# A change to a kernel

A Trainium2 kernel in raw Bass. Each change is traced through the code before it is run; then its result is given, and at the end why.

## The inputs

From the reference program:

~~~python
kernel_name = 'mk_lm_tower_d1_tok_ids768_r4_43e9fb'
~~~

The reference program's inputs, by name, type and shape:

~~~text
x: int32 [64, 128]
L0_tok_weight: float32 [50257, 192]
L0_attn_gate1: float32 []
L0_attn_in_proj_w: float32 [1030, 192]
L0_attn_conv_w: float32 [640, 4]
L0_attn_conv_b: float32 [640]
L0_attn_dt_bias: float32 [6]
L0_attn_A_log: float32 [6]
L0_attn_D: float32 [6]
L0_attn_norm_w: float32 [384]
L0_attn_out_proj_w: float32 [192, 384]
L0_ffn_Wsc: float32 [192, 4]
L0_ffn_bsc: float32 [4]
L0_ffn_W1c: float32 [4, 192, 768]
L0_ffn_b1c: float32 [4, 768]
L0_ffn_W2c: float32 [4, 768, 192]
L0_ffn_b2c: float32 [4, 192]
L0_ffn_Wsu: float32 [192, 4]
L0_ffn_bsu: float32 [4]
L0_ffn_W1u: float32 [4, 192, 768]
L0_ffn_b1u: float32 [4, 768]
L0_ffn_W2u: float32 [4, 768, 192]
L0_ffn_b2u: float32 [4, 192]
~~~

## The kernel

This version passes the check below. Parts that the changes do not touch are left out, as marked.

~~~python
from contextlib import ExitStack
import concourse.bass as bass
from concourse import mybir
F32 = mybir.dt.float32
I32 = mybir.dt.int32
BF16 = mybir.dt.bfloat16
ALU = mybir.AluOpType
ACT = mybir.ActivationFunctionType
AX = mybir.AxisListType
ds = bass.ds
P = 128
SEQS, L = 64, 128
NT = SEQS * L
D = 192
DB = D - P
GS = 4
NG = SEQS // GS
GL = GS * L
INNER, STATE, TAPS, HD = 384, 128, 4, 64
HEADS = INNER // HD
XBC = INNER + 2 * STATE
XT, ZT = XBC // P, INNER // P
PROJ = 2 * INNER + 2 * STATE + HEADS
F = 768
FC = F // P
FH = F // 2
NE = 4
CAP = NT // NE
LIST = NT
NLIST = NE * LIST + P
DUMMY = NT
UT = 4
TL = UT * P
TT = (NT // TL + NE, (NT - CAP) // TL + NE)
TS = NT // TL
BITS = 28
SEARCH = BITS // UT
LISTING = SEARCH + 2
CREDIT = 1
MAGIC = 12582912.0
QMAX, QEPS, LNEPS = 127.0, 1e-8, 1e-5
NO_SLOT = 40000.0
STEPS = dict(quant=4, clip=4, tap=10, dt0=1, soft=12, ssd=4, h1=2, pick1=2, pick2=11, find=6)
def wait(eng, sem, value):
    if not (isinstance(value, int) and value <= 0):
        eng.wait_ge(sem, value)
def wait_apart(eng, sem, value, marks):
    if not (isinstance(value, int) and value <= 0):
        eng.wait_ge(sem, value)
        if not isinstance(value, int):
            eng.sem_inc(marks, 1)
class Chain:
    def __init__(self, eng, sem, turn, steps):
        self.eng, self.sem, self.base, self.steps, self.n = eng, sem, turn * steps, steps, 0
    def __call__(self, ins, marks=None):
        self.n += 1
        ins.then_inc(self.sem, 1)
        if marks is None:
            self.eng.wait_ge(self.sem, self.base + self.n)
        else:
            wait_apart(self.eng, self.sem, self.base + self.n, marks)
    def end(self):
        assert self.n == self.steps, (self.n, self.steps)
def stages(i, u):
    it = 4 * i + u
    return [it - k if not isinstance(it, int) or 0 <= it - k < NG else None for k in range(5)]
def earlier(i, u, k):
    return 2 * i + (u - k) // 2
def pipeline(eng, body):
    for u in range(4):
        body(0, u)
    with eng.Fori(1, NG // 4) as i:
        for u in range(4):
            body(i, u)
    for u in range(4):
        body(NG // 4, u)
def build(nc, A, out):
    with ExitStack() as ctx:
        def sb(name, shape, dt=F32, c=ctx):
            return c.enter_context(nc.sbuf_tensor(name, shape, dt))
        def sem(name):
            return ctx.enter_context(nc.semaphore(name))
        def bank(name):
            return ctx.enter_context(nc.psum_tensor(name, [P, 512], F32))
        hr_dram = nc.dram_tensor("hr_dram", [NT + P, 2 * D], F32, kind="Internal").ap()
        list_c = nc.dram_tensor("list_c", [NLIST, 1], I32, kind="Internal").ap()
        list_u = nc.dram_tensor("list_u", [NLIST, 1], I32, kind="Internal").ap()
        out_rows = out.rearrange("b l c -> (b l) c")
# ... lines 89 to 103 left out
        w1a = sb("w1a", [P, NE * F])
        w1b = sb("w1b", [P, NE * FH])
        w2s = sb("w2s", [P, NE * FC * D])
        b1s, b2s = sb("b1s", [P, NE * FC]), sb("b2s", [P, NE * D])
        turn_of = [sb(f"turn_of{m}", [1, 2, TT[m]], I32) for m in range(2)]
        turns_e = [sb(f"turns_e{m}", [1, 2, NE], I32) for m in range(2)]
        turns_n = [sb(f"turns_n{m}", [1, 1], I32) for m in range(2)]
        lst = sb("lst", [1, 4, NE])
        trow = sb("trow", [1, 4, TT[0]])
        slot_u = sb("slot_u", [P, SEQS], I32)
        iota = sb("iota", [1, TT[0]])
        base_e = sb("base_e", [1, NE])
        a = ctx.enter_context(ExitStack())
        win_a, win_b = sb("win_a", [P, PROJ], c=a), sb("win_b", [DB, PROJ], c=a)
# ... lines 118 to 156 left out
        w1a_u = sb("w1a_u", [P, NE * F])
        w1b_u = sb("w1b_u", [P, NE * FH])
        w2s_u = sb("w2s_u", [P, NE * FC * D])
# ... lines 160 to 167 left out
        ids = sb("ids", [P, UT, 1], I32)
        xg = sb("xg", [P, UT, 2 * D])
        og = sb("og", [P, UT, D])
        fx_a, fx_b = sb("fx_a", [P, 2, P]), sb("fx_b", [P, 2, P])
        NC = NE * SEQS + NE
        cnt_a, cnt_b, ones_b, lt_b = (sb(n, [P, w], BF16) for n, w in (("cnt_a", NC), ("cnt_b", NC), ("ones_b", P), ("lt_b", P)))
        ht = sb("ht", [P, 2, F])
# ... lines 175 to 177 left out
        hid, outp = ((mm0, mm1), (sg0, sg1)), (cx, yb)
        DTC, SQC, RTC, PFC, OUTC = 0, 32, 64, 96, 128
# ... lines 180 to 204 left out
        marks_dve, marks_pe, marks_pool, marks_act, marks_sp = (
            sem(f"marks_{n}") for n in ("dve", "pe", "pool", "act", "sp"))
# ... lines 207 to 210 left out
        n_w = 16 * (5 + NE)
        def of_both(name):
            return [sem(f"{name}{m}") for m in range(2)]
        f_t, f_x, f_m1, f_ge, f_m2, f_r, f_o = (of_both(n) for n in (
            "tile_transposed", "tile_x", "tile_hidden_product", "tile_gelu", "tile_out_product", "tile_rest", "tile_out"))
        f_id, f_g, f_s = ([[sem(f"{n}{m}_{u}") for u in range(UT)] for m in range(2)]
                          for n in ("tile_ids", "tile_gathered", "tile_scattered"))
        s_first = sem("first_mixture_done")
        def turn(i, body):
            for u in range(UT):
                body(i, u, i * UT + u)
        def turns(eng, m, body, start=1):
            n = 1 + eng.value_load(turns_n[m][0:1, 0:1], min_val=0, max_val=TT[m] - 1)
            with eng.Fori(start, TT[m]) as i:
                with eng.If(i < n):
                    turn(i, body)
            return n
        def load_experts(eng, to, names, done):
            w1a_, w1b_, w2_, b1_, b2_ = to
            w1, w2, b1, b2 = (A[n] for n in names)
            eng.dma_start(w1a_[:, :].rearrange("p (e f) -> p e f", e=NE), w1[:, 0:P, :].rearrange("e p f -> p e f")).then_inc(done, 16)
            for n in range(2):
                eng.dma_start(w1b_[n * DB:(n + 1) * DB, :].rearrange("p (e f) -> p e f", e=NE),
                              w1[:, P:D, n * FH:(n + 1) * FH].rearrange("e p f -> p e f")).then_inc(done, 16)
            eng.dma_start(b1_[:, :], b1).then_inc(done, 16)
            for e in range(NE):
                eng.dma_start(w2_[:, e * FC * D:(e + 1) * FC * D].rearrange("p (c n) -> p c n", c=FC),
                             w2[e].rearrange("(c p) n -> p c n", p=P)).then_inc(done, 16)
            eng.dma_start(b2_[:, :], b2).then_inc(done, 16)
        def experts_sp(sp, m):
            sp.wait_ge(s_tab, m + 1)
            if m == 0:
                sp.wait_ge(s_fill, 48)
                for p in range(2):
                    sp.wait_ge(s_sc[p], 64 * (NG // 2))
            else:
                for p in range(2):
                    sp.wait_ge(s_su[p], 64 * (NG // 2))
                sp.wait_ge(s_first, 1)
            lists = (list_c, list_u)[m]
            def body(i, u, t):
                row = sp.value_load(turn_of[m][0:1, 0, ds(i, 1)], min_val=0, max_val=NLIST - TL)
                wait_apart(sp, f_s[m][u], 16 * i, marks_sp)
                sp.dma_start(ids[:, u, :], lists[ds(row + u * P, P), :]).then_inc(f_id[m][u], 16)
            turn(0, body)
            turns(sp, m, body)
        @block.sync
        def _(sp):
            for dst_, src in (
                (xids[:, 0:SEQS], A["x_t"]), (win_a[:, :], A["w_in"][0:P, :]), (win_b[:, :], A["w_in"][P:D, :]),
# ... lines 261 to 267 left out
            ):
                sp.dma_start(dst_, src).then_inc(s_wa, 16)
            sp.wait_ge(s_const, 1)
            for lst_ in (list_c, list_u):
                sp.dma_start(lst_.rearrange("(p n) o -> p (n o)", p=P), fill[:, :]).then_inc(s_fill, 16)
            sp.dma_start(hr_dram[NT:NT + P, :], zrow[:, :]).then_inc(s_fill, 16)
            load_experts(sp, (w1a, w1b, w2s, b1s, b2s), ("w1c", "w2c", "b1c", "b2c"), s_wc)
            def body(i, u):
                g = stages(i, u)[3]
                if g is not None:
                    sp.wait_ge(s_xn2, g + 1)
                    sp.dma_start(hr_by_seq[:, ds(GS * g, GS), :], hr[:, (u + 1) % 2, :, :]).then_inc(s_st[(u + 1) % 2], 16)
            pipeline(sp, body)
            experts_sp(sp, 0)
            experts_sp(sp, 1)
        @block.gpsimd
        def _(pool):
            chain = [0]
            def link(ins):
                chain[0] += 1
                ins.then_inc(c_pool, 1)
                pool.wait_ge(c_pool, chain[0])
# ... lines 290 to 307 left out
            def gather(g, u):
                p = u % 2
                wait_apart(pool, s_ve, g - 1, marks_pool)
                nc.gpsimd.tensor_copy(gidx[:, p, :], xids[:, ds(GS * g, GS)]).then_inc(s_idx, 1)
                wait_apart(pool, s_idx, g + 1, marks_pool)
                for j in range(GS):
                    nc.gpsimd.indirect_dma_start(
                        out=gath[:, p, j, :], out_offset=None, in_=A["table"][:, :],
                        in_offset=bass.IndirectOffsetOnAxis(ap=gidx[:, p, j:j + 1], axis=0)).then_inc(s_gath[p], 16)
            def body(i, u):
                g1, g2, g3, g4, g5 = stages(i, u)
                def seg_left(g, p, j):
                    wait_apart(pool, s_dt, g + 1, marks_pool)
                    wait_apart(pool, s_sg, GS * g + j - 1, marks_pool)
                    nc.gpsimd.tensor_tensor(seg_l[:, j % 2, :, :], le[:, :].unsqueeze(1).broadcast_to([P, HEADS, P]),
                                            dta[:, p, j, :].unsqueeze(2).broadcast_to([P, HEADS, P]),
                                            ALU.mult).then_inc(s_sl, 1)
                def gate_y(j):
                    if g3 is None:
                        return
                    p, js = u % 2, slice(j * L, (j + 1) * L)
                    if j == 0:
                        wait_apart(pool, s_z, g3 + 1, marks_pool)
                        wait_apart(pool, s_zc, ZT * (g3 + 1), marks_pool)
                    wait_apart(pool, s_yd, GS * g3 + j + 1, marks_pool)
                    nc.gpsimd.tensor_tensor(ybuf[:, p, :, js], ybuf[:, p, :, js], zs[:, p, :, js], ALU.mult).then_inc(s_y2, 1)
# ... lines 334 to 341 left out
                if g4 is not None:
                    wait_apart(pool, s_ms, g4 + 1, marks_pool)
                    nc.gpsimd.tensor_tensor(rs[:, :], ms[:, :], neghalf[:, :], ALU.pow).then_inc(s_rs, 1)
                if g3 is not None:
                    seg_left(g3, u % 2, 3)
                if g1 is not None:
                    wait_apart(pool, s_ve, g1 + 1, marks_pool)
                    nc.gpsimd.tensor_tensor(rstd1[:, u % 2, :], ve1[:, u % 2, :], neghalf[:, :], ALU.pow).then_inc(s_rstd, 1)
                    wait_apart(pool, s_rstd, g1 + 1, marks_pool)
                    wait_apart(pool, s_tr1, 2 * g1, marks_pool)
                    for j in range(GS):
                        last = nc.gpsimd.tensor_scalar(xn[:, j, :], h0[:, j, :], mv1[:, j, 0:1],
# ... lines 354 to 358 left out
                if g1 is not None:
                    wait_apart(pool, s_xn, g1 + 1, marks_pool)
                    wait_apart(pool, s_h1, 2 * (g1 - 3), marks_pool)
                    nc.gpsimd.tensor_tensor(hx[:, u % 4, :, :], h0[:, :, :], xn[:, :, :], ALU.add).then_inc(s_hx, 1)
                if g2 is not None:
                    seg_left(g2, (u + 1) % 2, 0)
                gate_y(2)
                if g4 is not None:
                    wait_apart(pool, s_ve2, g4 + 1, marks_pool)
                    nc.gpsimd.tensor_tensor(rstd2[:, :], ve2[:, :], neghalf[:, :], ALU.pow).then_inc(s_rstd2, 1)
                    wait_apart(pool, s_rstd2, g4 + 1, marks_pool)
                    nc.gpsimd.tensor_tensor(nm2[:, :], mv2[:, :, 0], rstd2[:, :], ALU.mult).then_inc(s_nm2, 1)
                    wait_apart(pool, s_nm2, g4 + 1, marks_pool)
                    nc.gpsimd.tensor_scalar(nm2[:, :], nm2[:, :], -1.0, 1.0, ALU.mult, ALU.mult).then_inc(s_nr2, 1)
                gate_y(3)
                if g2 is not None:
                    seg_left(g2, (u + 1) % 2, 1)
                if g5 is not None:
                    p = u % 2
                    wait_apart(pool, s_dest, CREDIT + g5 + 1, marks_pool)
                    for j in range(GS):
                        nc.gpsimd.indirect_dma_start(
                            out=list_c[:, :], out_offset=bass.IndirectOffsetOnAxis(ap=desti[:, p, j:j + 1], axis=0),
                            in_=toki[:, p, j:j + 1], in_offset=None).then_inc(s_sc[p], 16)
                if g5 is not None:
                    wait_apart(pool, s_sc[u % 2], 64 * (earlier(i, u, 4) + 1), marks_pool)
                    pool.sem_inc(s_scd, 1)
            gather(0, 0)
            wait_apart(pool, s_fill, 48, marks_pool)
            pipeline(pool, body)
            def list_dropped(i, p):
                wait_apart(pool, s_su[p], 64 * i, marks_pool)
                g = 2 * i + p
                nc.gpsimd.tensor_copy(slot4[:, p, :], slot_u[:, ds(GS * g, GS)])
                nc.gpsimd.tensor_copy(tok4[:, p, :], tok[:, ds(GS * g, GS)]).then_inc(s_s4, 1)
                wait_apart(pool, s_s4, g + 1, marks_pool)
                for j in range(GS):
                    nc.gpsimd.indirect_dma_start(
                        out=list_u[:, :], out_offset=bass.IndirectOffsetOnAxis(ap=slot4[:, p, j:j + 1], axis=0),
                        in_=tok4[:, p, j:j + 1], in_offset=None,
                        bounds_check=NE * LIST - 1, oob_is_err=False).then_inc(s_su[p], 16)
            def experts(m):
                def gather_tile(i, u, t):
                    wait_apart(pool, f_id[m][u], 16 * (i + 1), marks_pool)
                    nc.gpsimd.indirect_dma_start(
                        out=xg[:, u, :], out_offset=None, in_=hr_dram[:, :],
                        in_offset=bass.IndirectOffsetOnAxis(ap=ids[:, u, :], axis=0)).then_inc(f_g[m][u], 16)
                    if m == 1:
                        nc.gpsimd.indirect_dma_start(
                            out=og[:, u, :], out_offset=None, in_=out_rows,
                            in_offset=bass.IndirectOffsetOnAxis(ap=ids[:, u, :], axis=0),
                            bounds_check=NT - 1, oob_is_err=False).then_inc(f_g[m][u], 16)
                def scatter_tile(u, t):
                    wait_apart(pool, f_o[m], t + 1, marks_pool)
                    nc.gpsimd.indirect_dma_start(
                        out=out_rows, out_offset=bass.IndirectOffsetOnAxis(ap=ids[:, u, :], axis=0),
                        in_=osb[:, u, :], in_offset=None, bounds_check=NT - 1, oob_is_err=False).then_inc(f_s[m][u], 16)
                def body(i, u, t):
                    gather_tile(i, u, t)
                    if not (isinstance(t, int) and t < 2):
                        scatter_tile((u - 2) % UT, t - 2)
                def listing_turn(i):
                    for u in range(UT):
                        body(i, u, i * UT + u)
                        if u % 2:
                            list_dropped(i - LISTING, u // 2)
                turn(0, body)
                if m == 0:
                    with pool.Fori(1, LISTING) as i:
                        turn(i, body)
                    wait_apart(pool, s_slot, 1, marks_pool)
                    listing_turn(LISTING)
                    with pool.Fori(LISTING + 1, TS) as i:
                        listing_turn(i)
                    n = turns(pool, m, body, TS)
                    for g in range(TS - LISTING, NG // 2):
                        for p in range(2):
                            list_dropped(g, p)
                else:
                    n = turns(pool, m, body)
                for u in (UT - 2, UT - 1):
                    scatter_tile(u, (n - 1) * UT + u)
                for u in range(UT):
                    wait_apart(pool, f_s[m][u], 16 * n, marks_pool)
            for p in range(2):
                wait_apart(pool, s_st[p], CREDIT + 16 * (NG // 2), marks_pool)
            experts(0)
            pool.sem_inc(s_first, 1)
# ... lines 447 to 449 left out
        def _(act):
# ... lines 451 to 455 left out
                def decays(j):
                    if g3 is None:
                        return
                    act.wait_ge(s_sg, GS * g3 + j + 1)
                    wait(act, s_m, GS * g3 + j - 1)
                    nc.scalar.activation(dec[:, j % 2, 0:3, :], sg0[:, 0:3 * P].rearrange("p (h s) -> p h s", h=3), ACT.Exp)
                    nc.scalar.activation(dec[:, j % 2, 3:6, :], sg1[:, 0:3 * P].rearrange("p (h s) -> p h s", h=3),
                                         ACT.Exp).then_inc(s_e, 1)
# ... lines 464 to 477 left out
                def silus():
                    if g2 is None:
                        return
                    p = (u + 1) % 2
                    act.wait_ge(s_cv, XT * (g2 + 1))
                    nc.scalar.activation(xbc[:, p, :, :], xbc[:, p, :, :], ACT.Silu).then_inc(s_xbc, 1)
                    act.wait_ge(s_zc, ZT * g2 + 1)
                    nc.scalar.activation(zs[:, p, 0, :], zs[:, p, 0, :], ACT.Silu).then_inc(s_z, 1)
                def from_tp(g, k, half):
                    rows = (P, DB)[half]
                    if g is None:
                        return
                    if k == 2:
                        act.wait_ge(s_tr2, 2 * g + half + 1)
                        wait(act, s_rt, g)
                        nc.scalar.copy((x2t_a, x2t_b)[half][:, :], tp[0:rows, :]).then_inc(s_x2t, 1)
                    else:
                        act.wait_ge(s_tr1, 2 * g + half + 1)
                        wait(act, s_mm, (XT + ZT) * (g - 1))
                        nc.scalar.copy((xt_a, xt_b)[half][:, u % 2, :], tp[0:rows, :]).then_inc(s_xt, 1)
# ... lines 498 to 534 left out
            def experts(m):
                b1_ = (b1s, b1s_u)[m]
                def copy_x(T, u):
                    act.wait_ge(f_t[m], T + 1)
                    wait(act, f_m1[m], T - 1)
                    nc.scalar.copy(fx_a[:, u % 2, :], tp[:, 0:P])
                    for n in range(2):
                        last = nc.scalar.copy(fx_b[n * DB:(n + 1) * DB, u % 2, :], tp[0:DB, P:2 * P])
                    last.then_inc(f_x[m], 1)
                def gelus(T, u, e):
                    wait(act, f_m2[m], T - 1)
                    wait_apart(act, f_m1[m], T + 1, marks_act)
                    for k in range(FC):
                        c = k % 3
                        last = nc.scalar.activation(ht[:, u % 2, k * P:(k + 1) * P], hid[u % 2][k // 3][:, c * P:(c + 1) * P],
                                                    ACT.Gelu, bias=b1_[:, ds(e * FC + k, 1)])
                    last.then_inc(f_ge[m], 1)
                def whole_turn(i):
                    e = act.value_load(turn_of[m][0:1, 1, ds(i, 1)], min_val=0, max_val=NE - 1)
                    copy_x(UT * i, 0)
                    for u in range(UT):
                        if u < UT - 1:
                            copy_x(UT * i + u + 1, u + 1)
                        gelus(UT * i + u, u, e)
                whole_turn(0)
                n = 1 + act.value_load(turns_n[m][0:1, 0:1], min_val=0, max_val=TT[m] - 1)
                with act.Fori(1, TT[m]) as i:
                    with act.If(i < n):
                        whole_turn(i)
            act.wait_ge(s_free, 1)
            load_experts(act, (w1a_u, w1b_u, w2s_u, b1s_u, b2s_u), ("w1u", "w2u", "b1u", "b2u"), s_wu)
            act.wait_ge(s_tab, 1)
# ... lines 567 to 573 left out
        def _(pe):
# ... lines 575 to 578 left out
            def body(i, u):
                g1, g2, g3, g4, g5 = stages(i, u)
                def cap(v):
                    return min(v, NG) if isinstance(v, int) else v
                def seg(j):
                    if g3 is None:
                        return
                    pe.wait_ge(s_sl, GS * g3 + j + 1)
                    wait(pe, s_e, GS * g3 + j)
                    for b, bank_ in enumerate((sg0, sg1)):
                        last = mmul(bank_[:, 0:3 * P], gt[:, :], seg_l[:, j % 2, 3 * b:3 * b + 3, :], start=True, stop=True)
                    last.then_inc(s_sg, 1)
                def cbx(j):
                    if g3 is None:
                        return
                    p, js = u % 2, slice(j * L, (j + 1) * L)
                    pe.wait_ge(s_xbc, g3 + 1)
                    wait(pe, s_xd, GS * g3 + j)
                    mmul(cx[:, 0:P], xbc[:, p, ZT, js], xbc[:, p, ZT + 1, js], start=True, stop=True)
                    for c in range(ZT):
                        last = nc.tensor.transpose(cx[:, (c + 1) * P:(c + 2) * P], xbc[:, p, c, js], ident[:, :])
                    last.then_inc(s_cx, 1)
                def y(j):
                    if g3 is None:
                        return
                    pe.wait_ge(s_m, GS * g3 + j + 1)
                    wait(pe, s_yd, GS * g3 + j)
                    for h in range(HEADS):
                        r = (h % 2) * HD
                        last = mmul(yb[r:r + HD, (h // 2) * P:(h // 2 + 1) * P], xd[:, j % 2, h * HD:(h + 1) * HD],
                                    mix[:, j % 2, h, :], start=True, stop=True)
                    last.then_inc(s_yp, 1)
# ... lines 611 to 651 left out
                def out_product(q):
                    if g4 is None:
                        return
                    wait(pe, s_h1, 2 * g4 + q)
                    if q == 0:
                        pe.wait_ge(s_ms, g4 + 1)
                        wait(pe, s_d, g4)
                    for j in range(2):
                        for c in range(ZT):
                            last = mmul(misc[:, OUTC + j * D:OUTC + (j + 1) * D],
                                        ybuf[:, (u + 1) % 2, c, (2 * q + j) * L:(2 * q + j + 1) * L],
                                        wo[:, c, :], start=(c == 0), stop=(c == ZT - 1))
                    last.then_inc(s_o, 1)
# ... lines 665 to 696 left out
                def prefixes():
                    if g5 is None:
                        return
                    pe.wait_ge(s_oh, CREDIT + g5 + 1)
                    wait(pe, s_dest, CREDIT + g5)
                    wait(pe, s_h1, 2 * cap(g5 + 2))
                    mmul(misc[:, PFC:PFC + GS * NE], lt[:, :], oh[:, :, 0, :], start=True, stop=False)
                    mmul(misc[:, PFC:PFC + GS * NE], ones[:, :], acc[:, 0:GS, :], start=False, stop=True).then_inc(s_pf, 1)
                seg(0)
                dt()
# ... lines 707 to 735 left out
            pe.wait_ge(s_cmp, 1)
            mmul(yb[:, 0:NE], ones[:, :], acc[:, 0, :], start=True, stop=True).then_inc(s_cnt, 1)
            def experts(m):
                w1a_, w1b_, w2_ = ((w1a, w1b, w2s), (w1a_u, w1b_u, w2s_u))[m]
                def transpose_x(i, u, T):
                    pe.wait_ge(f_g[m][u], 16 * (m + 1) * (i + 1))
                    wait(pe, f_x[m], T)
                    nc.tensor.transpose(tp[:, 0:P], xg[:, u, D:D + P], ident[:, :])
                    nc.tensor.transpose(tp[0:DB, P:2 * P], xg[:, u, D + P:2 * D], ident[:, :]).then_inc(f_t[m], 1)
                def hidden_product(T, u, e):
                    pe.wait_ge(f_x[m], T + 1)
                    wait(pe, f_ge[m], T - 1)
                    for c in range(3):
                        for n in range(2):
                            mmul(hid[u % 2][n][:, c * P:(c + 1) * P], w1a_[:, e * F + (3 * n + c) * P:e * F + (3 * n + c + 1) * P],
                                 fx_a[:, u % 2, :], start=True, stop=False)
                        for n in range(2):
                            r = slice(n * DB, (n + 1) * DB)
                            last = mmul(hid[u % 2][n][:, c * P:(c + 1) * P], w1b_[r, e * FH + c * P:e * FH + (c + 1) * P],
                                        fx_b[r, u % 2, :], start=False, stop=True)
                    last.then_inc(f_m1[m], 1)
                def out_product(T, u, e):
                    pe.wait_ge(f_ge[m], T + 1)
                    wait(pe, f_o[m], T - 1)
                    for k in range(FC):
                        last = mmul(outp[u % 2][:, 0:D], ht[:, u % 2, k * P:(k + 1) * P],
                                    w2_[:, (e * FC + k) * D:(e * FC + k + 1) * D], start=(k == 0), stop=(k == FC - 1))
                    last.then_inc(f_m2[m], 1)
                def count(T):
                    pe.wait_ge(s_cmp, T + 2)
                    mmul(misc[:, 0:NC], ones_b[:, :], cnt_a[:, :], start=True, stop=False)
                    mmul(misc[:, 0:NC], lt_b[:, :], cnt_b[:, :], start=False, stop=True).then_inc(s_cnt, 1)
                def whole_turn(i, e):
                    T = UT * i
                    transpose_x(i, 0, T)
                    for u in range(UT):
                        if u < UT - 1:
                            transpose_x(i, u + 1, T + u + 1)
                        hidden_product(T + u, u, e)
                        if u:
                            out_product(T + u - 1, u - 1, e)
                            if m == 0:
                                count(T + u - 1)
                    out_product(T + UT - 1, UT - 1, e)
                    if m == 0:
                        count(T + UT - 1)
                whole_turn(0, 0)
                for e in range(NE):
                    n = pe.value_load(turns_e[m][0:1, 0, e:e + 1], min_val=0, max_val=TT[m])
                    first = 0 if e == 0 else 1 + pe.value_load(turns_e[m][0:1, 1, e:e + 1], min_val=0, max_val=TT[m])
                    with pe.Fori(1 if e == 0 else 0, NT // TL if m == 0 else TT[1] - NE) as i:
                        with pe.If(i < n):
                            whole_turn(i + first, e)
            pe.wait_ge(s_wc, n_w)
            pe.wait_ge(s_keys, 1)
            experts(0)
# ... lines 792 to 796 left out
        def _(dve):
# ... lines 798 to 800 left out
            def link(ins):
                n_setup[0] += 1
                ins.then_inc(c_setup, 1)
                dve.wait_ge(c_setup, n_setup[0])
# ... lines 805 to 812 left out
            def norm_stats(x, st, mv, ve, link):
                for j in range(GS):
                    last = v.bn_stats(st[:, j, :], x(j))
                link(last, marks_dve)
                for j in range(GS):
                    last = v.bn_aggr(mv[:, j, :], st[:, j, :])
                link(last)
                return ts(ve, mv[:, :, 1], LNEPS, None, ALU.add)
            def quantise(g, u, turn_):
                p, link = u % 2, Chain(dve, ch["quant"], g, STEPS["quant"])
                dve.wait_ge(s_gath[p], 64 * (turn_ + 1))
                link(v.tensor_reduce(q1[:, 0, :], gath[:, p, :, :], AX.X, ALU.max, apply_absolute_value=True))
                link(ts(q1[:, 1, :], q1[:, 0, :], 1.0 / QMAX, QEPS, ALU.mult, ALU.max))
                link(v.reciprocal(q1[:, 2, :], q1[:, 1, :]))
                wait(dve, s_hx, g)
                for j in range(GS):
                    last = ts(h0[:, j, :], gath[:, p, j, :], q1[:, 2, j:j + 1], MAGIC, ALU.mult, ALU.add)
                link(last)
                link.end()
            quantise(0, 0, 0)
            def body(i, u):
# ... lines 834 to 839 left out
                def clip():
                    if g1 is None:
                        return
                    p, link = u % 2, chains["clip"]
                    link(ts(h0[:, :, :], h0[:, :, :], MAGIC, QMAX, ALU.subtract, ALU.min))
                    for j in range(GS):
                        last = ts(h0[:, j, :], h0[:, j, :], -QMAX, q1[:, 1, j:j + 1], ALU.max, ALU.mult)
                    link(last)
                    norm_stats(lambda j: h0[:, j, :], st1, mv1, ve1[:, p, :], link).then_inc(s_ve, 1)
                    link.end()
                def steps_abs():
                    if g2 is None:
                        return
                    p, link = (u + 1) % 2, chains["dt0"]
                    dve.wait_ge(s_dtp, g2 + 1)
                    link(tt(dtr[:, p, :, :], misc[:, DTC:DTC + GS * HEADS].rearrange("p (j h) -> p j h", j=GS),
                            dtb[:, :].unsqueeze(1).broadcast_to([P, GS, HEADS]), ALU.add))
                    link.end()
                    x_ = dtr[:, p, :, :].rearrange("p j h -> p (j h)")
                    stt(out=dab[:, p, :, :].rearrange("p j h -> p (j h)"), in0=x_, scalar=-1.0, in1=x_,
                        op0=ALU.mult, op1=ALU.max).then_inc(s_dab, 1)
                def steps_softplus():
# ... lines 862 to 865 left out
                    U, DTR, DTS = flat(dtu[:, p, :, :]), flat(dtr[:, p, :, :]), flat(dts[:, p, :, :])
# ... lines 867 to 911 left out
                def y(j):
                    if g3 is None:
                        return
                    p, js = u % 2, slice(j * L, (j + 1) * L)
                    if j == 0:
                        wait(dve, s_o, 2 * (g3 - 1))
                    dve.wait_ge(s_yp, GS * g3 + j + 1)
                    for c in range(ZT):
                        last = stt(out=ybuf[:, p, c, js], in0=xbc[:, p, c, js], scalar=dskip[:, c:c + 1],
                                   in1=yb[:, c * P:(c + 1) * P], op0=ALU.mult, op1=ALU.add)
                    last.then_inc(s_yd, 1)
                def mean_square():
                    if g4 is None:
                        return
                    dve.wait_ge(s_ssq, g4 + 1)
                    ts(ms[:, :], misc[:, SQC:SQC + GS], 1.0 / INNER, LNEPS, ALU.mult, ALU.add).then_inc(s_ms, 1)
# ... lines 928 to 941 left out
                def stats2():
                    if g4 is None:
                        return
                    dve.wait_ge(s_h1, 2 * g4 + 2)
                    norm_stats(lambda j: hr[:, (u + 1) % 2, j, 0:D], st2, mv2, ve2[:, :], chains["h1"]).then_inc(s_ve2, 1)
                    chains["h1"].end()
# ... lines 948 to 980 left out
                def places():
# ... lines 982 to 991 left out
                    v.tensor_copy(desti[:, p, :], dest[:, :])
                    v.tensor_copy(toki[:, p, :], tok[:, ds(GS * g5, GS)]).then_inc(s_dest, 1)
                steps_abs()
                conv(0)
# ... lines 996 to 1023 left out
            def link(ins):
                nf[0] += 1
                ins.then_inc(c_find, 1)
                dve.wait_ge(c_find, nf[0])
# ... lines 1028 to 1031 left out
            def turn_table(m, counts):
                link(tt(lst[:, 0, :], counts, base_e[:, :], ALU.subtract))
                link(ts(lst[:, 1, :], lst[:, 0, :], float(TL - 1), 1.0 / TL, ALU.add, ALU.mult))
                link(ts(lst[:, 1, :], lst[:, 1, :], 0.5 - 0.5 / TL, MAGIC, ALU.subtract, ALU.add))
                link(ts(lst[:, 1, :], lst[:, 1, :], MAGIC, None, ALU.subtract))
                link(ts(lst[:, 1, 0:1], lst[:, 1, 0:1], 1.0, None, ALU.max))
                link(v.tensor_copy(lst[:, 2, 0:1], lst[:, 1, 0:1]))
                for e in range(1, NE):
                    link(tt(lst[:, 2, e:e + 1], lst[:, 2, e - 1:e], lst[:, 1, e:e + 1], ALU.add))
                link(ts(lst[:, 3, :], lst[:, 1, :], -float(TL), float(LIST), ALU.mult, ALU.add))
                r = trow[:, :, 0:TT[m]]
                link(ts(r[:, 1, :], r[:, 0, :], float(TL), None, ALU.mult))
                link(v.memset(r[:, 2, :], 0.0))
                for e in range(NE - 1):
                    link(ts(r[:, 3, :], r[:, 0, :], lst[:, 2, e:e + 1], None, ALU.is_ge))
                    tt(r[:, 2, :], r[:, 2, :], r[:, 3, :], ALU.add)
                    link(stt(out=r[:, 1, :], in0=r[:, 3, :], scalar=lst[:, 3, e:e + 1], in1=r[:, 1, :],
                             op0=ALU.mult, op1=ALU.add))
                v.tensor_copy(turn_of[m][:, 0, :], r[:, 1, :])
                v.tensor_copy(turn_of[m][:, 1, :], r[:, 2, :])
                v.tensor_copy(turns_e[m][:, 0, :], lst[:, 1, :])
                stt(out=turns_e[m][:, 1, :], in0=lst[:, 2, :], scalar=-1.0, in1=lst[:, 1, :], op0=ALU.add, op1=ALU.subtract)
                ts(turns_n[m][:, :], lst[:, 2, NE - 1:NE], -1.0, None, ALU.add).then_inc(s_tab, 1)
            turn_table(0, yb[0:1, 0:NE])
            for p in range(2):
# ... lines 1057 to 1078 left out
            def search(t):
                link = Chain(dve, ch["find"], t, STEPS["find"])
                dve.wait_ge(s_cnt, t + 2)
                link(v.tensor_reduce(tot[:, :], counts, AX.X, ALU.add))
                link(ts(tot[:, :], tot[:, :], float(CAP), None, ALU.is_ge))
                link(tt(tot[:, :], tot[:, :], step[:, :], ALU.mult))
                link(tt(thr[:, :], thr[:, :], tot[:, :], ALU.add))
                link(ts(step[:, :], step[:, :], 0.5, None, ALU.mult))
                link(tt(cand[:, :], thr[:, :], step[:, :], ALU.add))
                link.end()
                tt(cnt(cnt_a), key[:, :, :], eb(cand), ALU.is_ge).then_inc(s_cmp, 1)
            def above():
                dve.wait_ge(s_cnt, BITS + 2)
                tt(cmp_[:, :, :], key[:, :, :], eb(thr), ALU.is_gt)
                link(tt(eqk[:, :, :], key[:, :, :], eb(thr), ALU.is_equal))
                v.tensor_copy(cnt(cnt_a), cmp_[:, :, :]).then_inc(s_cmp, 1)
            def at_threshold():
                dve.wait_ge(s_cnt, BITS + 3)
                link(v.tensor_reduce(tot[:, :], counts, AX.X, ALU.add))
                link(ts(need[:, :], tot[:, :], -1.0, float(CAP), ALU.mult, ALU.add))
                for e in range(NE):
                    last = v.tensor_tensor_scan(out=scn[:, e, :], data0=eqk[:, e, :], data1=zero[:, :], initial=0.0,
                                                op0=ALU.add, op1=ALU.add)
                link(last)
                v.tensor_copy(cnt(cnt_b), eqk[:, :, :])
                tt(cnt(cnt_a), scn[:, :, :], eqk[:, :, :], ALU.subtract).then_inc(s_cmp, 1)
            def dropped():
                dve.wait_ge(s_cnt, BITS + 4)
# ... lines 1107 to 1118 left out
                v.tensor_copy(cnt(cnt_b), cmp_[:, :, :])
                tt(cnt(cnt_a), scn[:, :, :], cmp_[:, :, :], ALU.subtract).then_inc(s_cmp, 1)
            def slots():
                dve.wait_ge(s_cnt, BITS + 5)
                link(tt(tmp[:, :, :], counts, cmp_[:, :, :], ALU.mult))
                link(v.tensor_reduce(slotf[:, :], tmp[:, :, :].rearrange("p e b -> p b e"), AX.X, ALU.add))
                link(ts(drop[:, :], drop[:, :], -NO_SLOT, NO_SLOT, ALU.mult, ALU.add))
                link(tt(slotf[:, :], slotf[:, :], drop[:, :], ALU.add))
                v.tensor_copy(slot_u[:, :], slotf[:, :]).then_inc(s_slot, 1)
                turn_table(1, misc[0:1, NE * SEQS:NC])
                dve.sem_inc(s_cmp, 1)
            def experts(m):
                b2_ = (b2s, b2s_u)[m]
                def body(i, u, t):
                    rest = xg[:, u, 0:D] if m == 0 else og[:, u, :]
                    e = dve.value_load(turn_of[m][0:1, 1, ds(i, 1)], min_val=0, max_val=NE - 1)
                    dve.wait_ge(f_g[m][u], 16 * (m + 1) * (i + 1))
                    tt(osb[:, u, :], rest, b2_[:, ds(e * D, D)], ALU.add).then_inc(f_r[m], 1)
                    dve.wait_ge(f_r[m], t + 1)
                    dve.wait_ge(f_m2[m], t + 1)
                    tt(osb[:, u, :], outp[u % 2][:, 0:D], osb[:, u, :], ALU.add).then_inc(f_o[m], 1)
                def searching(i, u, t):
                    body(i, u, t)
                    search(t)
                def ranking(i, u, t):
                    body(i, u, t)
                    (above, at_threshold, dropped, slots)[u]()
                def passing(i, u, t):
                    body(i, u, t)
                    dve.sem_inc(s_cmp, 1)
                if m == 0:
                    turn(0, searching)
                    with dve.Fori(1, SEARCH) as i:
                        turn(i, searching)
                    turn(SEARCH, ranking)
                    turns(dve, m, passing, SEARCH + 1)
                else:
                    turn(0, body)
                    turns(dve, m, body)
# ... lines 1158 to 1163 left out
_INS = ["x_t", "table", "w_in", "conv_w", "conv_b", "dt_bias", "a_log", "d_skip", "norm_w", "gate", "w_out",
        "w_route", "b_route", "w4", "iota", "base_e", "w1c", "w2c", "b1c", "b2c", "w1u", "w2u", "b1u", "b2u"]
def kernel(x, L0_tok_weight, L0_attn_gate1, L0_attn_in_proj_w, L0_attn_conv_w, L0_attn_conv_b, L0_attn_dt_bias,
# ... lines 1167 to 1171 left out
    def rows(v):
        return np.broadcast_to(np.asarray(v).reshape(1, -1), (P, np.asarray(v).size))
    def by_part(b):
        return np.asarray(b).reshape(NE * FC, P).T
    a = {
# ... lines 1177 to 1180 left out
        "w_route": np.concatenate([L0_ffn_Wsc, L0_ffn_Wsu], axis=1),
        "b_route": rows(np.concatenate([L0_ffn_bsc, L0_ffn_bsu])),
        "w4": np.broadcast_to(np.arange(NE, 0, -1, dtype=np.float32), (P, NE)),
        "iota": np.arange(TT[0], dtype=np.float32).reshape(1, TT[0]),
        "base_e": (np.arange(NE) * LIST).astype(np.float32).reshape(1, NE),
        "w1c": L0_ffn_W1c, "w2c": L0_ffn_W2c, "b1c": by_part(L0_ffn_b1c), "b2c": rows(L0_ffn_b2c),
        "w1u": L0_ffn_W1u, "w2u": L0_ffn_W2u, "b1u": by_part(L0_ffn_b1u), "b2u": rows(L0_ffn_b2u),
# ... lines 1188 to 1190 left out
    for name in _INS:
        arrays[f"in_{name}_dram"] = np.ascontiguousarray(a[name])
        args[name] = nc.dram_tensor(f"in_{name}_dram", arrays[f"in_{name}_dram"].shape,
                                    mybir.dt.from_np(arrays[f"in_{name}_dram"].dtype), kind="ExternalInput").ap()
    out = nc.dram_tensor("out_0_dram", (SEQS, L, D), F32, kind="ExternalOutput").ap()
# ... lines 1196 to 1199 left out
~~~

## The check

Each version is built for the chip and then run in the instruction-level simulator with its race detector on. The run must end, and the outputs must be finite and agree with the reference within bounds. A version can fail by a data race, a semaphore race, a deadlock, NaN or inf, wrong values, a read of memory that it has not written, or a refusal by the build. The simulator fills memory that was never written with NaN and refuses most reads of bytes that still belong to an earlier tile.

## Change 1, to the kernel above

~~~diff
--- before.py
+++ after.py
@@ -105,13 +105,12 @@
         w1b = sb("w1b", [P, NE * FH])
         w2s = sb("w2s", [P, NE * FC * D])
         b1s, b2s = sb("b1s", [P, NE * FC]), sb("b2s", [P, NE * D])
-        turn_of = [sb(f"turn_of{m}", [1, 2, TT[m]], I32) for m in range(2)]
-        turns_e = [sb(f"turns_e{m}", [1, 2, NE], I32) for m in range(2)]
+        turn_of = [sb(f"turn_of{m}", [1, 2, TT[m] + 1], I32) for m in range(2)]
         turns_n = [sb(f"turns_n{m}", [1, 1], I32) for m in range(2)]
         lst = sb("lst", [1, 4, NE])
-        trow = sb("trow", [1, 4, TT[0]])
+        trow = sb("trow", [1, 4, TT[0] + 1])
         slot_u = sb("slot_u", [P, SEQS], I32)
-        iota = sb("iota", [1, TT[0]])
+        iota = sb("iota", [1, TT[0] + 1])
         base_e = sb("base_e", [1, NE])
         a = ctx.enter_context(ExitStack())
         win_a, win_b = sb("win_a", [P, PROJ], c=a), sb("win_b", [DB, PROJ], c=a)
@@ -168,6 +167,8 @@
         ids = sb("ids", [P, UT, 1], I32)
         xg = sb("xg", [P, UT, 2 * D])
         og = sb("og", [P, UT, D])
+        w1a_t, w1b_t = sb("w1a_t", [P, F]), sb("w1b_t", [P, FH])
+        ids_s = sb("ids_s", [P, UT, 1], I32)
         fx_a, fx_b = sb("fx_a", [P, 2, P]), sb("fx_b", [P, 2, P])
         NC = NE * SEQS + NE
         cnt_a, cnt_b, ones_b, lt_b = (sb(n, [P, w], BF16) for n, w in (("cnt_a", NC), ("cnt_b", NC), ("ones_b", P), ("lt_b", P)))
@@ -211,7 +212,8 @@
         n_w = 16 * (5 + NE)
         def of_both(name):
             return [sem(f"{name}{m}") for m in range(2)]
-        f_t, f_x, f_m1, f_ge, f_m2, f_r, f_o = (of_both(n) for n in (
+        f_w, f_c, f_t, f_x, f_m1, f_ge, f_m2, f_r, f_o = (of_both(n) for n in (
+            "turn_weights", "tile_ids_copied",
             "tile_transposed", "tile_x", "tile_hidden_product", "tile_gelu", "tile_out_product", "tile_rest", "tile_out"))
         f_id, f_g, f_s = ([[sem(f"{n}{m}_{u}") for u in range(UT)] for m in range(2)]
                           for n in ("tile_ids", "tile_gathered", "tile_scattered"))
@@ -250,7 +252,8 @@
             lists = (list_c, list_u)[m]
             def body(i, u, t):
                 row = sp.value_load(turn_of[m][0:1, 0, ds(i, 1)], min_val=0, max_val=NLIST - TL)
-                wait_apart(sp, f_s[m][u], 16 * i, marks_sp)
+                wait_apart(sp, f_c[m], UT * (i - 1) + u + 1, marks_sp)
+                wait_apart(sp, f_g[m][u], 16 * (m + 1) * i, marks_sp)
                 sp.dma_start(ids[:, u, :], lists[ds(row + u * P, P), :]).then_inc(f_id[m][u], 16)
             turn(0, body)
             turns(sp, m, body)
@@ -400,6 +403,8 @@
             def experts(m):
                 def gather_tile(i, u, t):
                     wait_apart(pool, f_id[m][u], 16 * (i + 1), marks_pool)
+                    wait_apart(pool, f_r[m], t - UT + 1, marks_pool)
+                    wait_apart(pool, f_t[m], t - UT + 1, marks_pool)
                     nc.gpsimd.indirect_dma_start(
                         out=xg[:, u, :], out_offset=None, in_=hr_dram[:, :],
                         in_offset=bass.IndirectOffsetOnAxis(ap=ids[:, u, :], axis=0)).then_inc(f_g[m][u], 16)
@@ -410,13 +415,16 @@
                             bounds_check=NT - 1, oob_is_err=False).then_inc(f_g[m][u], 16)
                 def scatter_tile(u, t):
                     wait_apart(pool, f_o[m], t + 1, marks_pool)
+                    wait_apart(pool, f_c[m], t + 1, marks_pool)
                     nc.gpsimd.indirect_dma_start(
-                        out=out_rows, out_offset=bass.IndirectOffsetOnAxis(ap=ids[:, u, :], axis=0),
+                        out=out_rows, out_offset=bass.IndirectOffsetOnAxis(ap=ids_s[:, u, :], axis=0),
                         in_=osb[:, u, :], in_offset=None, bounds_check=NT - 1, oob_is_err=False).then_inc(f_s[m][u], 16)
                 def body(i, u, t):
                     gather_tile(i, u, t)
-                    if not (isinstance(t, int) and t < 2):
-                        scatter_tile((u - 2) % UT, t - 2)
+                    if not (isinstance(t, int) and t < 3):
+                        scatter_tile((u + 1) % UT, t - 3)
+                    wait_apart(pool, f_s[m][u], 16 * i, marks_pool)
+                    nc.gpsimd.tensor_copy(ids_s[:, u, :], ids[:, u, :]).then_inc(f_c[m], 1)
                 def listing_turn(i):
                     for u in range(UT):
                         body(i, u, i * UT + u)
@@ -436,7 +444,7 @@
                             list_dropped(g, p)
                 else:
                     n = turns(pool, m, body)
-                for u in (UT - 2, UT - 1):
+                for u in range(1, UT):
                     scatter_tile(u, (n - 1) * UT + u)
                 for u in range(UT):
                     wait_apart(pool, f_s[m][u], 16 * n, marks_pool)
@@ -549,18 +557,16 @@
                         last = nc.scalar.activation(ht[:, u % 2, k * P:(k + 1) * P], hid[u % 2][k // 3][:, c * P:(c + 1) * P],
                                                     ACT.Gelu, bias=b1_[:, ds(e * FC + k, 1)])
                     last.then_inc(f_ge[m], 1)
-                def whole_turn(i):
-                    e = act.value_load(turn_of[m][0:1, 1, ds(i, 1)], min_val=0, max_val=NE - 1)
-                    copy_x(UT * i, 0)
-                    for u in range(UT):
-                        if u < UT - 1:
-                            copy_x(UT * i + u + 1, u + 1)
-                        gelus(UT * i + u, u, e)
-                whole_turn(0)
-                n = 1 + act.value_load(turns_n[m][0:1, 0:1], min_val=0, max_val=TT[m] - 1)
-                with act.Fori(1, TT[m]) as i:
-                    with act.If(i < n):
-                        whole_turn(i)
+                def body(i, u, t):
+                    if not (isinstance(t, int) and t == 0):
+                        e = act.value_load(turn_of[m][0:1, 1, ds(i if u else i - 1, 1)], min_val=0, max_val=NE - 1)
+                    copy_x(t, u)
+                    if not (isinstance(t, int) and t == 0):
+                        gelus(t - 1, (u - 1) % UT, e)
+                turn(0, body)
+                n = turns(act, m, body)
+                e = act.value_load(turn_of[m][0:1, 1, ds(n - 1, 1)], min_val=0, max_val=NE - 1)
+                gelus(UT * n - 1, UT - 1, e)
             act.wait_ge(s_free, 1)
             load_experts(act, (w1a_u, w1b_u, w2s_u, b1s_u, b2s_u), ("w1u", "w2u", "b1u", "b2u"), s_wu)
             act.wait_ge(s_tab, 1)
@@ -736,56 +742,51 @@
             pe.wait_ge(s_cmp, 1)
             mmul(yb[:, 0:NE], ones[:, :], acc[:, 0, :], start=True, stop=True).then_inc(s_cnt, 1)
             def experts(m):
-                w1a_, w1b_, w2_ = ((w1a, w1b, w2s), (w1a_u, w1b_u, w2s_u))[m]
+                w2_ = (w2s, w2s_u)[m]
                 def transpose_x(i, u, T):
                     pe.wait_ge(f_g[m][u], 16 * (m + 1) * (i + 1))
                     wait(pe, f_x[m], T)
                     nc.tensor.transpose(tp[:, 0:P], xg[:, u, D:D + P], ident[:, :])
                     nc.tensor.transpose(tp[0:DB, P:2 * P], xg[:, u, D + P:2 * D], ident[:, :]).then_inc(f_t[m], 1)
-                def hidden_product(T, u, e):
+                def hidden_product(i, u, T):
+                    if u == 0:
+                        pe.wait_ge(f_w[m], i + 1)
                     pe.wait_ge(f_x[m], T + 1)
                     wait(pe, f_ge[m], T - 1)
                     for c in range(3):
                         for n in range(2):
-                            mmul(hid[u % 2][n][:, c * P:(c + 1) * P], w1a_[:, e * F + (3 * n + c) * P:e * F + (3 * n + c + 1) * P],
+                            mmul(hid[u % 2][n][:, c * P:(c + 1) * P], w1a_t[:, (3 * n + c) * P:(3 * n + c + 1) * P],
                                  fx_a[:, u % 2, :], start=True, stop=False)
                         for n in range(2):
                             r = slice(n * DB, (n + 1) * DB)
-                            last = mmul(hid[u % 2][n][:, c * P:(c + 1) * P], w1b_[r, e * FH + c * P:e * FH + (c + 1) * P],
+                            last = mmul(hid[u % 2][n][:, c * P:(c + 1) * P], w1b_t[r, c * P:(c + 1) * P],
                                         fx_b[r, u % 2, :], start=False, stop=True)
                     last.then_inc(f_m1[m], 1)
-                def out_product(T, u, e):
+                def out_product(i, u, T):
+                    e = pe.value_load(turn_of[m][0:1, 1, ds(i, 1)], min_val=0, max_val=NE - 1)
                     pe.wait_ge(f_ge[m], T + 1)
                     wait(pe, f_o[m], T - 1)
                     for k in range(FC):
                         last = mmul(outp[u % 2][:, 0:D], ht[:, u % 2, k * P:(k + 1) * P],
-                                    w2_[:, (e * FC + k) * D:(e * FC + k + 1) * D], start=(k == 0), stop=(k == FC - 1))
+                                    w2_[:, ds(e * (FC * D) + k * D, D)], start=(k == 0), stop=(k == FC - 1))
                     last.then_inc(f_m2[m], 1)
+                    if m == 0:
+                        count(T)
                 def count(T):
                     pe.wait_ge(s_cmp, T + 2)
                     mmul(misc[:, 0:NC], ones_b[:, :], cnt_a[:, :], start=True, stop=False)
                     mmul(misc[:, 0:NC], lt_b[:, :], cnt_b[:, :], start=False, stop=True).then_inc(s_cnt, 1)
-                def whole_turn(i, e):
-                    T = UT * i
-                    transpose_x(i, 0, T)
-                    for u in range(UT):
-                        if u < UT - 1:
-                            transpose_x(i, u + 1, T + u + 1)
-                        hidden_product(T + u, u, e)
-                        if u:
-                            out_product(T + u - 1, u - 1, e)
-                            if m == 0:
-                                count(T + u - 1)
-                    out_product(T + UT - 1, UT - 1, e)
-                    if m == 0:
-                        count(T + UT - 1)
-                whole_turn(0, 0)
-                for e in range(NE):
-                    n = pe.value_load(turns_e[m][0:1, 0, e:e + 1], min_val=0, max_val=TT[m])
-                    first = 0 if e == 0 else 1 + pe.value_load(turns_e[m][0:1, 1, e:e + 1], min_val=0, max_val=TT[m])
-                    with pe.Fori(1 if e == 0 else 0, NT // TL if m == 0 else TT[1] - NE) as i:
-                        with pe.If(i < n):
-                            whole_turn(i + first, e)
+                def body(i, u, t):
+                    transpose_x(i, u, t)
+                    if not (isinstance(t, int) and t < 1):
+                        hidden_product(i if u else i - 1, (u - 1) % UT, t - 1)
+                    if not (isinstance(t, int) and t < 2):
+                        out_product(i if u > 1 else i - 1, (u - 2) % UT, t - 2)
+                turn(0, body)
+                n = turns(pe, m, body)
+                hidden_product(n - 1, UT - 1, UT * n - 1)
+                for u in (UT - 2, UT - 1):
+                    out_product(n - 1, u, UT * (n - 1) + u)
             pe.wait_ge(s_wc, n_w)
             pe.wait_ge(s_keys, 1)
             experts(0)
@@ -1039,7 +1040,7 @@
                 for e in range(1, NE):
                     link(tt(lst[:, 2, e:e + 1], lst[:, 2, e - 1:e], lst[:, 1, e:e + 1], ALU.add))
                 link(ts(lst[:, 3, :], lst[:, 1, :], -float(TL), float(LIST), ALU.mult, ALU.add))
-                r = trow[:, :, 0:TT[m]]
+                r = trow[:, :, 0:TT[m] + 1]
                 link(ts(r[:, 1, :], r[:, 0, :], float(TL), None, ALU.mult))
                 link(v.memset(r[:, 2, :], 0.0))
                 for e in range(NE - 1):
@@ -1049,8 +1050,6 @@
                              op0=ALU.mult, op1=ALU.add))
                 v.tensor_copy(turn_of[m][:, 0, :], r[:, 1, :])
                 v.tensor_copy(turn_of[m][:, 1, :], r[:, 2, :])
-                v.tensor_copy(turns_e[m][:, 0, :], lst[:, 1, :])
-                stt(out=turns_e[m][:, 1, :], in0=lst[:, 2, :], scalar=-1.0, in1=lst[:, 1, :], op0=ALU.add, op1=ALU.subtract)
                 ts(turns_n[m][:, :], lst[:, 2, NE - 1:NE], -1.0, None, ALU.add).then_inc(s_tab, 1)
             turn_table(0, yb[0:1, 0:NE])
             for p in range(2):
@@ -1129,11 +1128,20 @@
                 dve.sem_inc(s_cmp, 1)
             def experts(m):
                 b2_ = (b2s, b2s_u)[m]
+                w1a_, w1b_ = ((w1a, w1b), (w1a_u, w1b_u))[m]
+                def turn_weights(i):
+                    e = dve.value_load(turn_of[m][0:1, 1, ds(i, 1)], min_val=0, max_val=NE - 1)
+                    wait(dve, f_m1[m], UT * i)
+                    v.tensor_copy(w1a_t[:, :], w1a_[:, ds(e * F, F)])
+                    v.tensor_copy(w1b_t[:, :], w1b_[:, ds(e * FH, FH)]).then_inc(f_w[m], 1)
                 def body(i, u, t):
                     rest = xg[:, u, 0:D] if m == 0 else og[:, u, :]
                     e = dve.value_load(turn_of[m][0:1, 1, ds(i, 1)], min_val=0, max_val=NE - 1)
                     dve.wait_ge(f_g[m][u], 16 * (m + 1) * (i + 1))
+                    wait(dve, f_s[m][u], 16 * i)
                     tt(osb[:, u, :], rest, b2_[:, ds(e * D, D)], ALU.add).then_inc(f_r[m], 1)
+                    if u == 2:
+                        turn_weights(i + 1)
                     dve.wait_ge(f_r[m], t + 1)
                     dve.wait_ge(f_m2[m], t + 1)
                     tt(osb[:, u, :], outp[u % 2][:, 0:D], osb[:, u, :], ALU.add).then_inc(f_o[m], 1)
@@ -1146,6 +1154,7 @@
                 def passing(i, u, t):
                     body(i, u, t)
                     dve.sem_inc(s_cmp, 1)
+                turn_weights(0)
                 if m == 0:
                     turn(0, searching)
                     with dve.Fori(1, SEARCH) as i:
@@ -1181,7 +1190,7 @@
         "w_route": np.concatenate([L0_ffn_Wsc, L0_ffn_Wsu], axis=1),
         "b_route": rows(np.concatenate([L0_ffn_bsc, L0_ffn_bsu])),
         "w4": np.broadcast_to(np.arange(NE, 0, -1, dtype=np.float32), (P, NE)),
-        "iota": np.arange(TT[0], dtype=np.float32).reshape(1, TT[0]),
+        "iota": np.arange(TT[0] + 1, dtype=np.float32).reshape(1, TT[0] + 1),
         "base_e": (np.arange(NE) * LIST).astype(np.float32).reshape(1, NE),
         "w1c": L0_ffn_W1c, "w2c": L0_ffn_W2c, "b1c": by_part(L0_ffn_b1c), "b2c": rows(L0_ffn_b2c),
         "w1u": L0_ffn_W1u, "w2u": L0_ffn_W2u, "b1u": by_part(L0_ffn_b1u), "b2u": rows(L0_ffn_b2u),
~~~

### Trace

1. Diff, in order.
 - `turns_e` goes. `turn_of`, `trow`, `iota` gain one column.
 - New SBUF: `w1a_t` [128,768], `w1b_t` [128,384], `ids_s`.
 - New semaphores: `f_w`, `f_c`, two each.
 - SP reloads `ids` after `f_c` and `f_g`, no longer after `f_s`.
 - Pool gathers wait on `f_r` and `f_t`; scatters lag by three tiles and index through `ids_s`, which Pool copies.
 - ACT is skewed by one tile. PE is skewed: transpose t, hidden t-1, out t-2.
 - PE reads `w1a_t`/`w1b_t`, and `w2_` at a register offset.
 - DVE adds `turn_weights` and a wait on `f_s`. The `iota` input has 21 values.

2. Shapes. `TT` is (20, 16).
 - `turn_weights(i + 1)` peaks at index 20 (m=0) and 16 (m=1). The tables have 21 and 17 columns, so both are in bounds.
 - `r = trow[:, :, 0:TT[m] + 1]` fills both `turn_of` rows in full, and the expert value is a sum of three `is_ge` results, at most 3. The extra column is written before any read.
 - The lines that load `iota` and fill row 0 of `trow` are left out.
 - Removed `turns_e` has no printed reader left.

3. `ids`. Could SP overwrite indices still in use?
 - At turn 1, u=0, SP waits `f_c >= 1` and `f_g[0][0] >= 16` (32 for m=1). The gather has landed and the Pool copy is done.
 - The scatter no longer reads `ids`. At i=0 the values are at most 0 and vanish.
 - The gather for turn 1 needs `f_id >= 32`, so two turns' gathers never fill one `f_g` together. In m=1 the two DMAs of one turn share a full target of 32. No early pass exists.

4. `ids_s` and `osb`. Pool body t=4 issues `scatter_tile(1, 1)`, then waits `f_s[0][0] >= 16`, then rewrites `ids_s[:, 0]`.
 - Tile 0's scatter went out at t=3. The scatter itself waits `f_c >= t+1`, which the Trainium skill's GPSIMD page requires, since program order does not order the Q7 cores.
 - DVE rewrites `osb[:, 0]` only after `wait(dve, f_s[m][u], 16 * i)`.
 - At most one scatter per `f_s[u]` is outstanding. The tail scatters u=1,2,3, exactly the three lagging tiles.

5. `xg` and `og`. Gather t=4 waits `f_r >= 1` and `f_t >= 1`: DVE has read tile 0's residual and PE has transposed tile 0. These waits replace the protection that `f_s` gave through SP. At the m change, Pool waits all `f_s` before `s_first`, and SP waits `s_first`.

6. Can the skew deadlock?
 - DVE body t waits `f_m2 >= t+1`. `out_product(t)` lies in PE body t+2, after transposes t+1 and t+2.
 - Gather t+2 needs `f_r >= t-1`; Pool body t+1 before it scatters t-2, needing `f_o >= t-1`. DVE has finished bodies through t-1, giving `f_o = t`. Satisfied.
 - `gelus(t)` runs in ACT body t+1, after `copy_x(t+1)`, which needs only transpose t+1.

7. Is `turn_weights` at u=2 a cycle?
 - In turn 0, DVE body 2 waits `f_m1 >= 4`, thus hidden(3) in PE body 4. That follows transpose(4), hence gather 4: `f_r >= 1`, while DVE has already posted 3.
 - Pool body 3 scatters tile 0, needing `f_o >= 1`; DVE's body 0 gave it.
 - PE body 3 holds out(1) and `count(1)`, which needs `s_cmp >= 3`. Search(0) waits `s_cnt >= 2`, met by `count(0)` and the earlier count; for `count(0)` to run, `s_cmp` must be 2 before, from left-out lines, so search(0) makes 3.
 - hidden(3) needs `f_ge >= 2`, which is gelus(1); gelus(1) needs `f_m2 >= 0`. The chain runs.
 - hidden(4) needs `f_w >= 2`, posted in DVE body 2, before DVE body 3 waits for out(3) in PE body 5, behind hidden(4). At u=2 it is early enough.

8. Last turn, i=n-1. `turn_weights(n)` waits `f_m1 >= 4n`. hidden(4n-1) is in the PE epilogue, after body 4n-1 with out(4n-3) and its count. That needs transpose 4n-1 and `copy_x(4n-1)`, both inside the loops. DVE has finished bodies through 4n-3, so `s_cmp` reaches 4n-1 as `count(4n-3)` asks. No further gather is needed. ACT's trailing `gelus(4n-1)` and PE's two trailing outs complete the counts.

9. Ranking with the skew. `slots()` at t=31 waits `s_cnt >= 33`, that is `count(31)` in PE body 33. Its `s_cmp >= 33` comes from `dropped` at t=30. Gather 33 needs `f_r >= 30`; Pool body 32 scatters 29, `f_o >= 30`. Pool's `s_slot` wait comes only before turn 9, t=36. No cycle.

10. `w1a_t` reuse. PE reads turn i+1 behind `f_w >= i+2`; DVE writes it after `f_m1 >= 4(i+1)`, all reads of turn i.
 - At m=1, `turn_weights(0)` has value 0, so no wait. Does it overwrite reads of m=0? The surplus `turn_weights(n)` already waited `f_m1[0] >= 4n`, covering every one.
 - Its own write precedes DVE instructions whose `f_r` DVE later waited on, in a FIFO engine, so the two writes are ordered.

11. Does DVE read `w1a` before it is loaded, or write memory that phase one still owns?
 - DVE's earlier read of `b2s` also needed `s_wc`, but came after `f_g`. The DVE wait for `s_wc`/`s_wu` likely lies in lines left out after `experts`.
 - The new tiles are allocated beside `ids` and `xg`, after the phase-one stack, possibly on its bytes. Printed `for p in range(2):` after `turn_table(0)` opens a block left out, where phase-end waits may sit. Not decidable from print.

12. PSUM and banks. `hid` alternates by u%2 behind `f_ge >= T-1`; `outp` behind `f_o >= T-1`; `tp` behind `f_x >= T`; `ht` behind `f_m2`, `fx` behind `f_m1`, both T-1. For t=0 of m=1, PE had waited `f_ge >= 4n` and `f_x >= 4n`. Each bank has one user at a time. Accumulation starts and stops are unchanged.

13. Operands. `w2_[:, ds(e * (FC * D) + k * D, D)]` has maximum end (3*6+5)*192+192 = 4608, the tile's width. `turn_of` on PE is first read in out(0), after `f_g`, which follows SP's `s_tab` wait. The weight copies are fp32, SBUF to SBUF, single input. The new tiles take 4624 bytes per partition, a small amount; the total cannot be formed from the print.

14. Weighing. No fault is established. The riskiest new access is DVE's overwrite of `w1a_t` mid-turn, closed by `wait(dve, f_m1[m], UT * i)`. The remaining doubt is step 11's first copy, which rests on unprinted waits. The forecast is that the version should pass.

Verdict before the run: it passes the check (chance of passing: 77 in 100).

### Result

The version passed the check.

## Why change 1 passed

A near version failed with a data race:

~~~text
RaceCondition: Single-core race (core 0)
READ(ids_s) without proper synchronization with prior op WRITE(ids_s) which is Pool instruction #490, but this READ is only synchronized with Pool instructions through #480.
Prior Instruction I-1337 :  PL TensorCopy wait:S[tile_gathered0_0]>=16 out=[dt.int32@ids_s_set:[[4, 128], [1, 1]]] in=[dt.int32@ids_set:[[4, 128], [1, 1]]]  update:S[tile_ids_copied0]++1
[cut]
~~~

From that version to this one:

~~~diff
--- before.py
+++ after.py
@@ -254,4 +254,5 @@
                 row = sp.value_load(turn_of[m][0:1, 0, ds(i, 1)], min_val=0, max_val=NLIST - TL)
                 wait_apart(sp, f_c[m], UT * (i - 1) + u + 1, marks_sp)
+                wait_apart(sp, f_g[m][u], 16 * (m + 1) * i, marks_sp)
                 sp.dma_start(ids[:, u, :], lists[ds(row + u * P, P), :]).then_inc(f_id[m][u], 16)
             turn(0, body)
@@ -415,4 +416,5 @@
                 def scatter_tile(u, t):
                     wait_apart(pool, f_o[m], t + 1, marks_pool)
+                    wait_apart(pool, f_c[m], t + 1, marks_pool)
                     nc.gpsimd.indirect_dma_start(
                         out=out_rows, out_offset=bass.IndirectOffsetOnAxis(ap=ids_s[:, u, :], axis=0),
@@ -423,5 +425,4 @@
                         scatter_tile((u + 1) % UT, t - 3)
                     wait_apart(pool, f_s[m][u], 16 * i, marks_pool)
-                    wait_apart(pool, f_g[m][u], 16 * (m + 1) * (i + 1), marks_pool)
                     nc.gpsimd.tensor_copy(ids_s[:, u, :], ids[:, u, :]).then_inc(f_c[m], 1)
                 def listing_turn(i):
@@ -445,5 +446,4 @@
                     n = turns(pool, m, body)
                 for u in range(1, UT):
-                    wait_apart(pool, f_c[m], (n - 1) * UT + u + 1, marks_pool)
                     scatter_tile(u, (n - 1) * UT + u)
                 for u in range(UT):
~~~

The easiest place to break is the new `ids_s` handoff. Pool copies tile t's indices in body t and uses them three bodies later: `scatter_tile((u + 1) % UT, t - 3)`, so tile 0 is copied at t=0 and scattered at t=3. `f_o` orders only DVE's `osb`; nothing behind it waits for the copy. `wait_apart(pool, f_c[m], t + 1, marks_pool)` in `scatter_tile` does: copies post `f_c` in tile order, so t+1 means copy t is complete.

On Pool, the near version waited on `f_c` only in the tail; its other wait on `f_c` is SP's. Its message names the write, I-1337: the copy that waits `tile_gathered0_0` and posts `tile_ids_copied0`. The reader is cut off; likely it is an in-loop scatter's read of `ids_s`, synchronised with Pool only through #480 while the write is #490. The message thus shows that Pool order alone does not count. The Trainium skill's GPSIMD page gives the matching rule: the next Pool instruction is not held back by completion.

The original kernel had no copy: scatters read `ids`, filled by DMA behind `f_id`.

With the copy's `f_g` wait gone, SP's own `wait_apart(sp, f_g[m][u], 16 * (m + 1) * i, marks_sp)` keeps `ids` until the gather has landed; `f_c` covers the copy's read.

On a chip. No chip run of this version is shown, and a pass in the simulator leaves that open.

The trace in hindsight. The forecast was right. Step 4 decided it: it found the scatter's `f_c >= t+1` and tied it to the unordered Q7 cores, the line that the near version lacked. Step 3 closed the `ids` reload with both SP waits. Step 6 is false in one word: `copy_x(t+1)` does not need only transpose t+1, since its `wait(act, f_m1[m], T - 1)` also asks for hidden(t-1); PE issues that in body t, before transpose t+1, so the conclusion stands. Step 14 ranked the `w1a_t` overwrite as riskiest; the near run points to `ids_s` instead. Step 11 guessed where DVE's weight wait stands, and left open both that wait and the possible reuse of phase-one bytes; step 7 took the earlier `s_cmp` count from left-out lines. The pass settles these doubts for the simulated run.

To carry over. When a Pool compute instruction is added to make an index copy that a later Pool-issued indirect DMA reads, check that a wait or an explicit drain on Pool covers the copy's completion before the DMA at every place it is issued, in the loop as well as in the tail.
